# A change to a kernel

A Trainium2 kernel in raw Bass. Each change is traced through the code before it is run; then its result is given, and at the end why.

## The inputs

From the reference program:

~~~python
kernel_name = 'mk_adaln_ffn_d1_seqx_r2_87f809'
~~~

The reference program's inputs, by name, type and shape:

~~~text
x: float32 [32, 128, 2048]
cond_128: float32 [32, 128]
fside_S_0: float32 [128]
L0_cond_weight: float32 [128, 32, 9]
L0_cond_c_weight: float32 [128, 128]
L0_ffn_W_base: float32 [2048, 2048]
L0_ffn_b_base: float32 [2048]
L0_ffn_lora_A: float32 [16, 8, 2048]
L0_ffn_lora_B: float32 [16, 2048, 8]
L0_ffn_router_W: float32 [16, 2048]
L0_ffn_router_b: float32 [16]
L0_ffn_domain_prior: float32 [16]
L0_ffn_active: int32 [4]
~~~

## The kernel

This version passes the check below. Parts that the changes do not touch are left out, as marked.

~~~python
from contextlib import ExitStack
import concourse.bass as bass
from concourse import mybir
ALU = mybir.AluOpType
ACT = mybir.ActivationFunctionType
AX = mybir.AxisListType
F32 = mybir.dt.float32
F16 = mybir.dt.float16
BF16 = mybir.dt.bfloat16
I32 = mybir.dt.int32
ABSMAX = bass.bass_isa.ReduceOp.absmax
P = 128
N = 32
L = 2048
O = 2048
# ... lines 16 to 19 left out
M = L // R
TAP = K + R - 1
OC = 512
NOC = O // OC
KB = L // P
MB = M // P
E = 16
EA = 4
RK = 8
ZR = EA * RK
ZC = ZR + EA
SCALING = 16.0 / 8.0
EPS = 1e-12
EXPONENT = 0x7F800000
TOP = 2.0 ** 13
# ... lines 35 to 43 stand in the diff
        def sb(name, shape, dt):
            return ctx.enter_context(nc.sbuf_tensor(name, shape, dt))
        def sem(name):
            return ctx.enter_context(nc.semaphore(name))
        W16 = sb("W16", [P, (NOC * KB + LAG) * 2 * OC], F16)
        W32 = W16[:, :].bitcast(F32)
        xf = sb("xf", [P, G, M], F32)
        xh = sb("xh", [P, 2, G, M + 2], F16)
        hs = sb("hs", [P, 2, OC], F32)
# ... lines 53 to 65 stand in the diff
        cst = sb("cst", [P, 16], F32)
        cmx = sb("cmx", [P, 16], F32)
        wmx = sb("wmx", [P, NOC, KB], F32)
        junk = sb("junk", [P, 2, OC], BF16)
        wam = sb("wam", [P, NOC, 2], F32)
# ... lines 71 to 80 stand in the diff
        actf = sb("actf", [P, 4, EA], F32)
        jrow = sb("jrow", [P, EA], F32)
# ... lines 83 to 90 stand in the diff
        early = h16[:, 0, :, :, :].rearrange("p a k c -> p (a k c)").bitcast(F32)
        cT_sb = early[:, 0:N]
        cwT_sb = early[:, N:N + P]
        ctxn = early[0:N, 2 * P:3 * P]
        iot = early[:, 3 * P:4 * P]
        ioti = early[:, 4 * P:5 * P].bitcast(I32)
        cw_sb = early[:, 5 * P:5 * P + CG * K]
        late = W32[:, ((NOC - 1) * KB + LAG) * OC:(NOC * KB + LAG) * OC]
        A_raw = late[:, 0:L]
# ... lines 100 to 113 stand in the diff
        in_cw = sem("in_cw")
        in_A = sem("in_A")
        in_R = sem("in_R")
        in_B = sem("in_B")
        in_rb = sem("in_rb")
        in_b = sem("in_b")
# ... lines 120 to 126 stand in the diff
        prior_ready = sem("prior_ready")
        log_ready = sem("log_ready")
# ... lines 129 to 140 left out
        a_left = sem("a_left")
        a_max = sem("a_max")
        a_allmax = sem("a_allmax")
# ... lines 144 to 156 stand in the diff
        w_allmax = sem("w_allmax")
        w_scale = sem("w_scale")
# ... lines 159 to 162 left out
        xr_in = [sem("xr_in0"), sem("xr_in1")]
# ... lines 164 to 171 left out
        conv_done = sem("conv_done")
        bank_free = sem("bank_free")
# ... lines 174 to 179 stand in the diff
        z_ready = sem("z_ready")
# ... lines 181 to 193 stand in the diff
        def wraw(oc, kb, n=1):
            at = (oc * KB + kb + LAG) * OC
            return W32[:, at:at + n * OC]
        @block.sync
        def _(sp):
            def load_ctx(n):
                row = ctx_rows[n:n + 1, :] if isinstance(n, int) else ctx_rows[bass.ds(n, 1), :]
                sp.dma_start(ctxb[:, :], row.partition_broadcast(P)).then_inc(c_in, 16)
            def load_x(n):
                sp.wait_ge(x_hi, n)
                sp.wait_ge(x_lo, n)
                sp.dma_start(xf[:, :, :], xc[n]).then_inc(x_in, 16)
                load_ctx(n)
            def load_res(n, b):
                sp.dma_start(xres[:, b, :], xr[n]).then_inc(xr_in[b], 16)
            def load_w(oc):
                for q in range(4):
                    sp.dma_start(wraw(oc, 4 * q, 4), wt[oc, :, q * 4 * OC:(q + 1) * 4 * OC]).then_inc(in_W[oc][q], 16)
            sp.dma_start(cw_sb, cw).then_inc(in_cw, 16)
            sp.dma_start(xf[:, :, :], xc[0]).then_inc(x_in, 16)
            sp.wait_ge(t_zeroed, 1)
            for r in range(R):
                sp.dma_start(T32[r * CG:(r + 1) * CG, :, r * CG:(r + K) * CG], wconv).then_inc(in_T, 16)
            sp.dma_start(A_raw, loraA).then_inc(in_A, 16)
            sp.dma_start(R_raw, routerW).then_inc(in_R, 16)
            sp.dma_start(rbp[0:E, 0:2], router_bp).then_inc(in_rb, 16)
            sp.wait_ge(ctx_stored, 16)
            load_ctx(0)
# ... lines 222 to 254 stand in the diff
            with sp.Fori(2, N - 4, 2) as t:
                for b in range(2):
# ... lines 257 to 260 left out
            sp.wait_ge(out_done, 64 * N)
        @block.gpsimd
        def _(pool):
# ... lines 264 to 266 left out
            nc.gpsimd.memset(onesr[:, :], 1.0).then_inc(padded, 1)
            nc.gpsimd.memset(xh[:, :, :, 0:1], 0.0).then_inc(padded, 1)
# ... lines 269 to 276 stand in the diff
                pool.wait_ge(w_allmax, oc + 1)
            pool.wait_ge(c_max, 1)
            nc.gpsimd.partition_all_reduce(cmx[:, 8:11], cmx[:, 0:3], P, ABSMAX).then_inc(c_allmax, 1)
            pool.wait_ge(c_allmax, 1)
            pool.wait_ge(x_max, 1)
            nc.gpsimd.partition_all_reduce(amx[:, 1:2], amx[:, 0:1], P, ABSMAX).then_inc(x_allmax, 1)
            pool.wait_ge(x_allmax, 1)
            all_max(0)
# ... lines 285 to 299 stand in the diff
                pool.wait_ge(x_max, n + 1)
                pool.sem_inc(max_seen, 1)
                nc.gpsimd.partition_all_reduce(amx[:, 1:2], amx[:, 0:1], P, ABSMAX).then_inc(x_allmax, 1)
        @block.scalar
        def _(act):
            act.dma_start(acti[:, :], active.partition_broadcast(P)).then_inc(in_act, 16)
# ... lines 306 to 308 left out
            nc.scalar.copy(ctxn, Z[0:N, 0:P]).then_inc(ctx_left, 1)
            act.wait_ge(ctx_left, 1)
            act.dma_start(ctx_rows, ctxn).then_inc(ctx_stored, 16)
            def split_x(n, b):
                act.wait_ge(x_scale, n + 1)
                nc.scalar.activation(xh[:, 0, :, 1:M + 1], xf[:, :, :], ACT.Copy, scale=sc[:, b, 1:2]).then_inc(x_hi, 1)
            def split_h(n, b, mb):
                act.wait_ge(bank_free, 4 * n + mb + 1 + START_C)
                nc.scalar.activation(h16[:, b, 0, 4 * mb:4 * mb + 4, :].rearrange("p k c -> p (k c)"), hs[:, mb % 2, :],
                                     ACT.Copy, scale=sc[:, b, 2:3]).then_inc(h_hi, 1)
            def split_w(oc, kbs):
                act.wait_ge(w_scale, oc + 1)
                for kb in kbs:
                    if oc * KB + kb >= LAG:
                        act.wait_ge(w_lo, oc * KB + kb - LAG + 1)
                    nc.scalar.activation(wslot(oc, kb, 0), wraw(oc, kb), ACT.Copy, scale=wsc[:, oc, 0:1]).then_inc(w_hi, 1)
            summed = [0]
            def sum_w(oc, qs):
                for q in qs:
                    act.wait_ge(in_W[oc][q], 16)
                    for kb in range(4 * q, 4 * q + 4):
                        summed[0] += 1
                        if summed[0] > 2:
                            act.wait_ge(w_sum, summed[0] - 2)
                        nc.scalar.activation(junk[:, summed[0] % 2, :], wraw(oc, kb), ACT.Abs,
                                             accum_out=wmx[:, oc, kb:kb + 1]).then_inc(w_sum, 1)
            def exp(t):
                act.wait_ge(sm_step, SM_STEPS * t + 4)
# ... lines 337 to 343 stand in the diff
            split_x(0, 0)
            act.wait_ge(prior_ready, 1)
# ... lines 346 to 348 left out
            split_h(0, 0, 1)
            sum_w(0, [2, 3])
# ... lines 351 to 366 stand in the diff
            nc.scalar.activation(A16[:, :, ZR:ZC], AT32[:, :, ZR:ZC], ACT.Copy, scale=cst[:, 4:5]).then_inc(a_hi, 1)
            act.wait_ge(t_lo, 1)
            split_h(1, 1, 0)
# ... lines 370 to 385 stand in the diff
            exp(1)
            sum_w(2, [3])
            split_w(2, range(KB))
            sum_w(3, range(MAX_QUARTERS[3], 3))
# ... lines 390 to 414 left out
        def _(dve):
            step = [0]
            def link(ins):
                step[0] += 1
                ins.then_inc(dve_link, 1)
                dve.wait_ge(dve_link, step[0])
            nc.vector.memset(cmx[:, :], FLOOR).then_inc(y_free, START_Y)
            nc.vector.memset(tmp[:, :], 0.0).then_inc(bank_free, START_C)
# ... lines 423 to 425 left out
            link(nc.vector.tensor_tensor(actf[:, 2, :], actf[:, 0, :], actf[:, 1, :], ALU.add))
            link(nc.vector.tensor_scalar(actf[:, 3, :], actf[:, 2, :], 0.0, float(E - 1), ALU.max, ALU.min))
            dve.wait_ge(iotas, 2)
            link(nc.vector.tensor_scalar(jrow[:, :], actf[:, 3, :], float(RK), None, ALU.mult))
            nc.vector.tensor_copy(iot, ioti)
            link(nc.vector.tensor_copy(pcol[:, :], part[:, :]))
# ... lines 432 to 440 stand in the diff
                nc.vector.tensor_reduce(amx[:, 0:1], xf[:, :, :], AX.XY, ALU.max, apply_absolute_value=True).then_inc(x_max, 1)
            SCALE_STEPS = 5
            def scale_x(n, b):
                def wait(k):
                    dve.wait_ge(scale_step, SCALE_STEPS * n + k)
# ... lines 446 to 448 left out
                nc.vector.tensor_scalar(sc[:, b, 0:1], amx[:, 1:2], FLOOR, None, ALU.max).then_inc(scale_step, 1)
                wait(1)
# ... lines 451 to 453 left out
                nc.vector.tensor_scalar(tmp[:, 2:3], sc[:, b, 0:1], cmx[:, 10:11], cmx[:, 9:10], ALU.mult, ALU.add).then_inc(scale_step, 1)
                wait(2)
# ... lines 456 to 459 left out
                nc.vector.tensor_scalar(tmp[:, 4:5], tmp[:, 1:2], UNTOP, cst[:, 8:9], ALU.mult, ALU.mult).then_inc(scale_step, 1)
                wait(3)
                nc.vector.tensor_scalar(sc[:, b, 3:4], tmp[:, 3:4], TOP, None, ALU.mult).then_inc(scale_step, 1)
                nc.vector.tensor_scalar(tmp[:, 5:6], sc[:, b, 1:2], cst[:, 0:1], None, ALU.mult).then_inc(scale_step, 1)
                wait(5)
                nc.vector.tensor_tensor(sc[:, b, 2:3], tmp[:, 4:5], sc[:, b, 3:4], ALU.mult).then_inc(x_scale, 1)
            def split_x(n, b):
                dve.wait_ge(x_hi, n + 1)
                nc.vector.scalar_tensor_tensor(out=xh[:, 1, :, 1:M + 1], in0=xf[:, :, :], scalar=sc[:, b, 1:2],
                                               in1=xh[:, 0, :, 1:M + 1], op0=ALU.mult, op1=ALU.subtract).then_inc(x_lo, 1)
# ... lines 470 to 492 left out
            def make_scales(lo, hi):
                link(nc.vector.tensor_scalar(cmx[:, 8 + lo:8 + hi], cmx[:, 8 + lo:8 + hi], FLOOR, None, ALU.max))
                nc.vector.tensor_scalar(cst[:, lo:hi].bitcast(I32), cmx[:, 8 + lo:8 + hi].bitcast(I32), EXPONENT, EXPONENT,
                                        ALU.bitwise_and, ALU.bitwise_xor)
                link(nc.vector.tensor_scalar(cst[:, 8 + lo:8 + hi].bitcast(I32), cmx[:, 8 + lo:8 + hi].bitcast(I32), EXPONENT, None,
                                             ALU.bitwise_and))
                nc.vector.tensor_scalar(cst[:, 8 + lo:8 + hi], cst[:, 8 + lo:8 + hi], UNTOP, None, ALU.mult)
                return nc.vector.tensor_scalar(cst[:, lo:hi], cst[:, lo:hi], TOP, None, ALU.mult)
            def max_w(oc, qs):
                for q in qs:
                    dve.wait_ge(in_W[oc][q], 16)
                    nc.vector.tensor_reduce(wmx[:, oc, 4 * q:4 * q + 4], wraw(oc, 4 * q, 4).rearrange("p (k o) -> p k o", k=4), AX.X,
                                            ALU.max, apply_absolute_value=True).then_inc(w_qmax, 1)
            def scale_w(oc):
                maxed = sum(MAX_QUARTERS[0:oc + 1])
                dve.wait_ge(w_qmax, maxed)
                dve.wait_ge(w_sum, KB // 4 * (4 * (oc + 1) - maxed))
                nc.vector.tensor_reduce(wam[:, oc, 0:1], wmx[:, oc, :], AX.X, ALU.max).then_inc(w_max, 1)
# ... lines 511 to 514 left out
                link(nc.vector.tensor_scalar(wsc[:, oc, 1:2].bitcast(I32), wam[:, oc, 1:2].bitcast(I32), EXPONENT, None,
                                             ALU.bitwise_and))
                nc.vector.tensor_scalar(wsc[:, oc, 1:2], wsc[:, oc, 1:2], UNTOP, UNTOP, ALU.mult, ALU.mult)
                nc.vector.tensor_scalar(wsc[:, oc, 0:1], wsc[:, oc, 0:1], TOP, None, ALU.mult).then_inc(w_scale, 1)
            def low_w(oc, kbs):
                dve.wait_ge(w_scale, oc + 1)
                for kb in kbs:
# ... lines 522 to 532 stand in the diff
            max_x(0)
            dve.wait_ge(ctx_left, 1)
            nc.vector.tensor_reduce(cmx[0:N, 1:2], ctxn, AX.X, ALU.max, apply_absolute_value=True).then_inc(c_max, 1)
            dve.wait_ge(c_allmax, 1)
            make_scales(0, 3).then_inc(c_scale, 1)
# ... lines 538 to 540 left out
            nc.vector.tensor_scalar(rbp[0:E, 1:2], rbp[0:E, 1:2], EPS, None, ALU.add).then_inc(prior_ready, 1)
            dve.wait_ge(t_hi, 1)
            nc.vector.scalar_tensor_tensor(out=T16[:, 1, :, :], in0=T32, scalar=cst[:, 0:1],
                                           in1=T16[:, 0, :, :], op0=ALU.mult, op1=ALU.subtract).then_inc(t_lo, 1)
# ... lines 545 to 549 left out
            nc.vector.tensor_scalar(rpbc, rpbc, rbp[0:E, 3:4], None, ALU.add).then_inc(rpb_ready, 1)
# ... lines 551 to 559 left out
            low_w(0, range(KB // 2, 3 * KB // 4))
            scale_x(1, 1)
            scale_ctx(1)
            low_w(0, range(3 * KB // 4, KB))
            split_x(1, 1)
# ... lines 565 to 574 stand in the diff
            stage_h(1, 2)
            split_h(1, 1, 1)
            dve.wait_ge(a_hi, 2)
            nc.vector.scalar_tensor_tensor(out=A16[:, :, ZC:ZC + ZR], in0=AT32[:, :, 0:ZR], scalar=cst[:, 3:4],
                                           in1=A16[:, :, 0:ZR], op0=ALU.mult, op1=ALU.subtract).then_inc(a_lo, 1)
            nc.vector.scalar_tensor_tensor(out=A16[:, :, ZC + ZR:2 * ZC], in0=AT32[:, :, ZR:ZC], scalar=cst[:, 4:5],
                                           in1=A16[:, :, ZR:ZC], op0=ALU.mult, op1=ALU.subtract).then_inc(a_lo, 1)
# ... lines 582 to 592 stand in the diff
                def wait(k):
                    dve.wait_ge(sm_step, SM_STEPS * t + k)
                if not (isinstance(t, int) and t == 0):
                    dve.wait_ge(z_ready, t)
                dve.wait_ge(z_done, t + 1)
                nc.vector.tensor_scalar(yinv[:, b, 4:5], sc[:, b, 4:5], cst[:, 12:13], UNTOP, ALU.mult, ALU.mult)
                zb = bank[:, 0:2 * ZC]
                nc.vector.tensor_copy(zs[:, ZC:2 * ZC], zb[:, ZC:2 * ZC]).then_inc(sm_step, 1)
                wait(1)
                nc.vector.tensor_tensor(zs[:, 0:ZC], zb[:, 0:ZC], zs[:, ZC:2 * ZC], ALU.add).then_inc(sm_step, 1)
                wait(2)
                nc.vector.scalar_tensor_tensor(out=sm[:, 0:4], in0=zs[:, ZR:ZC], scalar=yinv[:, b, 4:5], in1=bias4[:, :],
                                               op0=ALU.mult, op1=ALU.add).then_inc(sm_step, 1)
                wait(3)
                nc.vector.tensor_reduce(sm[:, 4:5], sm[:, 0:4], AX.X, ALU.max, negate=True).then_inc(sm_step, 1)
                dve.wait_ge(sm_exp, t + 1)
                nc.vector.reciprocal(sm[:, 13:14], sm[:, 12:13]).then_inc(sm_step, 1)
# ... lines 610 to 687 stand in the diff
                    tile(t + b, b, True, True)
# ... lines 689 to 691 left out
        def _(pe):
            def conv(n, mb, free):
                pe.wait_ge(bank_free, free)
                for g in range(G):
                    o = C[mb % 2][:, g * P:(g + 1) * P]
                    for a in range(3):
                        for xp, wp in ((0, 0), (0, 1), (1, 0)):
                            mm = nc.tensor.matmul(o, xh[:, xp, g, mb * P + 2 - a:mb * P + 2 - a + P],
                                                  T16[:, wp, g, a * P:(a + 1) * P],
                                                  start=(a == 0 and xp == 0 and wp == 0), stop=(a == 2 and xp == 1))
                mm.then_inc(conv_done, 1)
            def z_products(b, kb, zbank):
                zb = zbank[:, 0:2 * ZC]
                nc.tensor.matmul(zb, h16[:, b, 0, kb, :], A16[:, kb, :], start=kb == 0, stop=False)
                return nc.tensor.matmul(zb[:, 0:ZC], h16[:, b, 1, kb, :], A16[:, kb, 0:ZC], start=False, stop=kb == KB - 1)
            def products(b, oc, bank, fresh=False, zbank=None):
                for kb in range(KB):
                    if fresh:
                        pe.wait_ge(w_lo, oc * KB + kb + 1)
# ... lines 711 to 729 stand in the diff
            nc.tensor.matmul(Z[0:N, 0:P], onesr[:, 0:N], biasr[:, :], start=False, stop=True).then_inc(ctx_made, 1)
            pe.wait_ge(sel_ready, 1)
            pe.wait_ge(in_A, 16)
            def picked(kb):
# ... lines 734 to 740 stand in the diff
            pe.wait_ge(t_lo, 1)
            pe.wait_ge(x_lo, 1)
            for mb in range(MB):
                conv(0, mb, mb + 1)
            pick_a(range(3 * KB // 4, KB))
            pe.wait_ge(in_R, 16)
            for kb in range(KB):
                mm = nc.tensor.matmul(picked(kb)[:, ZR:ZC], R_raw[:, kb * P:(kb + 1) * P], selr[0:E, :], start=True, stop=True)
            mm.then_inc(a_picked, 1)
# ... lines 750 to 757 stand in the diff
            pe.wait_ge(a_lo, 2)
            pe.wait_ge(bias4_left, 1)
# ... lines 760 to 825 stand in the diff
            tile(N - 2, 0, True)
            tile(N - 1, 1, False)
_OUT = (N, P, L)
def kernel(**inputs):
# ... lines 830 to 833 left out
    arrays = {
        "xc": i["x"].reshape(N, G, CG, M, R).transpose(0, 4, 2, 1, 3).reshape(N, P, G, M),
        "xr": i["x"],
        "wconv": i["L0_cond_weight"].reshape(G, CG, CG, K)[:, :, :, ::-1].transpose(2, 0, 3, 1).reshape(CG, G, K * CG),
        "ctx_w": np.concatenate([i["cond_128"].T, i["L0_cond_c_weight"].T], 1),
        "bias": i["fside_S_0"].reshape(1, P),
        "cw": i["L0_cond_weight"].reshape(P, CG * K),
        "wt": i["L0_ffn_W_base"].reshape(NOC, OC, MB, P, R).transpose(0, 3, 2, 4, 1).reshape(NOC, P, KB * OC),
# ... lines 842 to 848 stand in the diff
    arrays = {k: np.ascontiguousarray(v) for k, v in arrays.items()}
# ... lines 850 to 854 left out
~~~

## The check

Each version is built for the chip and then run in the instruction-level simulator with its race detector on. The run must end, and the outputs must be finite and agree with the reference within bounds. A version can fail by a data race, a semaphore race, a deadlock, NaN or inf, wrong values, a read of memory that it has not written, or a refusal by the build. The simulator fills memory that was never written with NaN and refuses most reads of bytes that still belong to an earlier tile. The race detector takes semaphore waits and drains, with what follows from them, as order. Queue order serves between TensorE's matmuls and transposes, except in the row-tile case below; on another engine it does not order a compute instruction's write after an earlier compute instruction's read, whatever the distance. It also counts as data races, when nothing orders them, two engines on one PSUM bank and 32-partition quadrant, reads included; two matmuls from different row tiles of one tiling mode into one bank and quadrant; and two Pool instructions in which different Q7 cores both read or both write the same 16 partitions, the cores being counted from each operand's start partition. A wait on an engine's compute instruction covers its earlier compute instructions. Most reads of SBUF or PSUM bytes last written under another tensor's name are refused, padding included.

## Change 1, to the kernel above

~~~diff
--- before.py
+++ after.py
@@ -35,9 +35,10 @@
 UNTOP = 2.0 ** -14
 FLOOR = 2.0 ** -40
 LAG = 4
+HUGE = 3e38
 START_C = 2
 START_Y = NOC
-SM_STEPS = 10
+SM_STEPS = 14
 def adaln_ffn(nc, xc, xr, wconv, ctx_w, bias, cw, wt, loraA, routerW, loraB, b_base, router_bp, active, out):
     ctx_rows = nc.dram_tensor("ctx_rows", (N, P), F32).ap()
     with ExitStack() as ctx:
@@ -53,13 +54,14 @@
         h16 = sb("h16", [P, 2, 2, KB, P], F16)
         T16 = sb("T16", [P, 2, G, TAP * CG], F16)
         A16 = sb("A16", [P, KB, 2 * ZC], F16)
-        Bs = sb("Bs", [P, 2, O], BF16)
+        B16 = sb("B16", [3 * ZR, O], F16)
+        biasb = sb("biasb", [P, O], F32)
         xres = sb("xres", [P, 2, O], F32)
         ctxb = sb("ctxb", [P, P], F32)
         ctxs = sb("ctxs", [P, P], F32)
-        identb = sb("identb", [P, P], BF16)
-        zcat = sb("zcat", [P, 2, 2 * P], BF16)
-        zT = sb("zT", [P, 2, 2 * P], BF16)
+        ident = sb("ident", [P, P], F16)
+        zcat = sb("zcat", [P, 2, P], F16)
+        zT = sb("zT", [P, 2, P], F16)
         sc = sb("sc", [P, 2, 8], F32)
         tmp = sb("tmp", [P, 8], F32)
         yinv = sb("yinv", [P, 2, 8], F32)
@@ -71,10 +73,10 @@
         wsc = sb("wsc", [P, NOC, 2], F32)
         amx = sb("amx", [P, 2], F32)
         zs = sb("zs", [P, 2 * ZC], F32)
-        zr = sb("zr", [P, 2, ZR], F32)
-        sm = sb("sm", [P, 24], F32)
-        sel = sb("sel", [P, ZR], F32)
-        selb = sb("selb", [P, ZR], BF16)
+        zr = sb("zr", [P, ZR], F32)
+        sm = sb("sm", [P, 26], F32)
+        sel = sb("sel", [P, 3 * ZR], F32)
+        picks = sb("picks", [P, 2], F32)
         selr = sb("selr", [P, EA], F32)
         acti = sb("acti", [P, EA], I32)
         part = sb("part", [P, 1], I32)
@@ -83,8 +85,6 @@
         pcol = sb("pcol", [P, 1], F32)
         rbp = sb("rbp", [P, 4], F32)
         bias4 = sb("bias4", [P, EA], F32)
-        braw = sb("braw", [P, 2, O // P], F32)
-        bpart = sb("bpart", [P, 3, O // P], BF16)
         onesr = sb("onesr", [1, P], F32)
         biasr = sb("biasr", [1, P], F32)
         T32 = h16[:, 1, :, :, :].rearrange("p a k c -> p (a k c)").bitcast(F32)[:, 0:G * TAP * CG].rearrange("p (g c) -> p g c", g=G)
@@ -100,14 +100,12 @@
         R_raw = late[0:E, L:2 * L]
         AT32 = late[:, 2 * L:2 * L + KB * ZC].rearrange("p (k c) -> p k c", k=KB)
         rpbc = late[0:E, 2 * L + KB * ZC:2 * L + KB * ZC + P]
-        BP = [late[:, 5 * L // 2 + i * O // 2:5 * L // 2 + (i + 1) * O // 2].bitcast(BF16) for i in range(3)]
         B_raw = xres[:, 1, :]
-        B_rest = xres[:, 0, :]
         Y = [ctx.enter_context(nc.psum_tensor(f"Y{i}", [P, OC], F32)) for i in range(NOC)]
         C = [ctx.enter_context(nc.psum_tensor(f"C{i}", [P, OC], F32)) for i in range(2)]
         Z = ctx.enter_context(nc.psum_tensor("Z", [P, OC], F32))
         Z1 = ctx.enter_context(nc.psum_tensor("Z1", [P, OC], F32))
-        Q = Z1[:, :].bitcast(BF16)
+        Q = Z1[:, :].bitcast(F16)
         in_act = sem("in_act")
         in_ctx = sem("in_ctx")
         in_T = sem("in_T")
@@ -120,7 +118,6 @@
         in_W = [[sem(f"in_W{i}_{q}") for q in range(4)] for i in range(NOC)]
         iotas = sem("iotas")
         padded = sem("padded")
-        bs_zeroed = sem("bs_zeroed")
         t_zeroed = sem("t_zeroed")
         dve_link = sem("dve_link")
         sel_ready = sem("sel_ready")
@@ -144,13 +141,12 @@
         a_scale = sem("a_scale")
         a_hi = sem("a_hi")
         a_lo = sem("a_lo")
-        b_part = sem("b_part")
-        b_rest = sem("b_rest")
-        bias_part = sem("bias_part")
-        bias_rows = sem("bias_rows")
         b_picked = sem("b_picked")
-        b_left = sem("b_left")
-        b_scaled = sem("b_scaled")
+        b_max = sem("b_max")
+        b_allmax = sem("b_allmax")
+        b_scale = sem("b_scale")
+        b_hi = sem("b_hi")
+        b_lo = sem("b_lo")
         w_sum = sem("w_sum")
         w_qmax = sem("w_qmax")
         w_max = sem("w_max")
@@ -174,6 +170,7 @@
         h_hi = sem("h_hi")
         h_lo = sem("h_lo")
         z_done = sem("z_done")
+        l_undo = sem("l_undo")
         first_undo = sem("first_undo")
         sm_step = sem("sm_step")
         sm_exp = sem("sm_exp")
@@ -181,13 +178,17 @@
         z_turned = sem("z_turned")
         zT_ready = sem("zT_ready")
         y_done = sem("y_done")
+        l_done = sem("l_done")
+        l_free = sem("l_free")
+        biased = sem("biased")
         y_free = sem("y_free")
         out_done = sem("out_done")
         block = ctx.enter_context(nc.Block())
         FIRST = [(0, 0), (1, 0), (0, 1), (1, 1), (0, 2), (1, 2), (0, 3), (1, 3)]
-        FIRST_BANK = {(0, 0): Y[0], (1, 0): C[0], (0, 1): Y[1], (1, 1): C[1], (0, 2): Y[2], (1, 2): Z, (0, 3): Y[3], (1, 3): Y[3]}
-        MAX_QUARTERS = [2, 2, 1, 1]
-        B_BANK = [(Y[2], Y[3]), (Y[1], Z1), (Y[2], Y[3]), (Y[1], C[1])]
+        L_FIRST = [C[0], C[1], Z, C[0], C[1], Z, Y[0], Y[1]]
+        L_BANK = [C[0], C[1], C[0], Z]
+        MAX_QUARTERS = [2, 1, 1, 1]
+        B_BANK = [Y[2], Y[3], C[0], C[1]]
         def wslot(oc, kb, half):
             at = ((oc * KB + kb) * 2 + half) * OC
             return W16[:, at:at + OC]
@@ -222,33 +223,35 @@
             load_w(0)
             load_x(1)
             sp.dma_start(B_raw, loraB).then_inc(in_B, 16)
-            sp.dma_start(braw[:, 0, :], b_base).then_inc(in_b, 16)
+            sp.dma_start(biasb[:, :], b_base.partition_broadcast(P)).then_inc(in_b, 16)
             load_w(1)
             load_w(2)
+            load_res(0, 0)
+            sp.wait_ge(b_picked, NOC)
+            load_res(1, 1)
             load_x(2)
             sp.wait_ge(a_lo, 2)
-            sp.wait_ge(b_picked, NOC)
             load_w(3)
-            load_res(0, 0)
-            load_res(1, 1)
-            def store(t, b, oc, left):
-                sp.wait_ge(y_free, left + START_Y)
+            load_x(3)
+            for t in range(2):
+                sp.wait_ge(y_free, START_Y + 7 + t)
+                sp.wait_ge(l_free, NOC * (t + 1))
+                sp.wait_ge(biased, t + 1)
+                sp.dma_start(out[t], xres[:, t, :]).then_inc(out_done, 64)
+                sp.wait_ge(out_done, 64 * (t + 1))
+                load_res(t + 2, t)
+            load_x(4)
+            def store(t, b, oc):
+                sp.wait_ge(y_free, 4 * t + oc + 1 + START_Y)
+                sp.wait_ge(l_free, 4 * t + oc + 1)
                 sp.dma_start(out[t, :, oc * OC:(oc + 1) * OC], xres[:, b, oc * OC:(oc + 1) * OC]).then_inc(out_done, 16)
-            for i, (t, oc) in enumerate(FIRST):
-                if i == 7:
-                    load_x(3)
-                store(t, t, oc, i + 1)
-            load_x(4)
-            sp.wait_ge(out_done, 16 * len(FIRST))
-            load_res(2, 0)
-            load_res(3, 1)
             def tile(t, b, more_x, more_res):
-                store(t, b, 0, 4 * t + 1)
-                store(t, b, 1, 4 * t + 2)
+                store(t, b, 0)
+                store(t, b, 1)
                 if more_x:
                     load_x(t + 3)
-                store(t, b, 2, 4 * t + 3)
-                store(t, b, 3, 4 * t + 4)
+                store(t, b, 2)
+                store(t, b, 3)
                 if more_res:
                     sp.wait_ge(out_done, 64 * (t + 1))
                     load_res(t + 2, b)
@@ -269,8 +272,6 @@
             nc.gpsimd.memset(xh[:, :, :, M + 1:M + 2], 0.0).then_inc(padded, 1)
             nc.gpsimd.memset(zcat[:, :, :], 0.0).then_inc(padded, 1)
             pool.wait_ge(padded, 4)
-            nc.gpsimd.memset(Bs[ZR * 2:P, 1, :], 0.0).then_inc(bs_zeroed, 1)
-            pool.wait_ge(bs_zeroed, 1)
             def all_max(oc):
                 pool.wait_ge(w_max, oc + 1)
                 nc.gpsimd.partition_all_reduce(wam[:, oc, 1:2], wam[:, oc, 0:1], P, ABSMAX).then_inc(w_allmax, 1)
@@ -285,15 +286,12 @@
             pool.wait_ge(x_max, 2)
             nc.gpsimd.partition_all_reduce(amx[:, 1:2], amx[:, 0:1], P, ABSMAX).then_inc(x_allmax, 1)
             pool.wait_ge(x_allmax, 2)
-            pool.wait_ge(b_part, 1)
-            nc.gpsimd.tensor_tensor(B_rest, B_raw, BP[0], ALU.subtract).then_inc(b_rest, 1)
-            pool.wait_ge(b_rest, 1)
             pool.wait_ge(a_max, 1)
             nc.gpsimd.partition_all_reduce(cmx[:, 11:13], cmx[:, 3:5], P, ABSMAX).then_inc(a_allmax, 1)
             pool.wait_ge(a_allmax, 1)
-            pool.wait_ge(b_part, 2)
-            nc.gpsimd.tensor_tensor(BP[2], B_rest, BP[1], ALU.subtract).then_inc(b_rest, 1)
-            pool.wait_ge(b_rest, 2)
+            pool.wait_ge(b_max, 1)
+            nc.gpsimd.partition_all_reduce(cmx[:, 13:14], cmx[:, 5:6], P, ABSMAX).then_inc(b_allmax, 1)
+            pool.wait_ge(b_allmax, 1)
             for oc in range(1, NOC):
                 all_max(oc)
             with pool.Fori(2, N, 1) as n:
@@ -337,7 +335,7 @@
                 nc.scalar.activation(sm[:, 8:12], sm[:, 0:4], ACT.Exp, bias=sm[:, 4:5], accum_out=sm[:, 12:13]).then_inc(sm_exp, 1)
             def copy_zT(t, b, turned):
                 act.wait_ge(z_turned, turned)
-                nc.scalar.copy(zT[:, b, :], Q[:, b * 2 * P:(b + 1) * 2 * P]).then_inc(zT_ready, 1)
+                nc.scalar.copy(zT[:, b, :], Q[:, b * P:(b + 1) * P]).then_inc(zT_ready, 1)
             act.wait_ge(c_scale, 1)
             act.wait_ge(in_T, 16 * R)
             nc.scalar.activation(T16[:, 0, :, :], T32, ACT.Copy, scale=cst[:, 0:1]).then_inc(t_hi, 1)
@@ -351,16 +349,13 @@
             split_h(0, 0, 2)
             split_h(0, 0, 3)
             split_w(0, range(3 * KB // 4))
-            act.wait_ge(in_B, 16)
-            nc.scalar.copy(BP[0], B_raw).then_inc(b_part, 1)
             split_w(0, range(3 * KB // 4, KB))
             split_x(1, 1)
             act.wait_ge(a_picked, 3)
             for i in range(2):
                 nc.scalar.copy(AT32[:, i * KB // 2:(i + 1) * KB // 2, :],
                                Y[i + 1][:, 0:KB // 2 * ZC].rearrange("p (k c) -> p k c", c=ZC)).then_inc(a_left, 1)
-            act.wait_ge(b_rest, 1)
-            nc.scalar.copy(BP[1], B_rest).then_inc(b_part, 1)
+            sum_w(1, [1])
             sum_w(1, [2])
             act.wait_ge(a_scale, 1)
             nc.scalar.activation(A16[:, :, 0:ZR], AT32[:, :, 0:ZR], ACT.Copy, scale=cst[:, 3:4]).then_inc(a_hi, 1)
@@ -370,16 +365,11 @@
             split_h(1, 1, 1)
             split_h(1, 1, 2)
             split_h(1, 1, 3)
+            act.wait_ge(b_picked, NOC)
+            act.wait_ge(b_scale, 1)
             for oc in range(NOC):
-                act.wait_ge(b_picked, oc + 1)
-                o = slice(oc * OC, (oc + 1) * OC)
-                nc.scalar.mul(Bs[:, 0, o], B_BANK[oc][0][:, :], SCALING).then_inc(b_left, 1)
-                nc.scalar.mul(Bs[0:2 * ZR, 1, o], B_BANK[oc][1][0:2 * ZR, :], SCALING).then_inc(b_left, 1)
+                nc.scalar.activation(B16[:, oc * OC:(oc + 1) * OC], B_BANK[oc][0:3 * ZR, :], ACT.Copy, scale=cst[0:3 * ZR, 5:6]).then_inc(b_hi, 1)
             sum_w(1, [3])
-            act.wait_ge(bias_part, 1)
-            act.wait_ge(bs_zeroed, 1)
-            for i in range(3):
-                act.dma_start(Bs[2 * ZR + i:2 * ZR + i + 1, 1, :], bpart[:, i, :]).then_inc(bias_rows, 16)
             exp(0)
             split_w(1, range(KB))
             sum_w(2, range(MAX_QUARTERS[2], 3))
@@ -432,9 +422,11 @@
             for j in range(EA):
                 ins = nc.vector.tensor_scalar(sel[:, RK * j:RK * j + RK], iot[:, 0:RK], jrow[:, j:j + 1], None, ALU.add)
             link(ins)
-            link(nc.vector.tensor_scalar(sel[:, :], sel[:, :], pcol[:, 0:1], None, ALU.is_equal))
-            nc.vector.tensor_copy(selb[:, :], sel[:, :])
-            nc.vector.tensor_scalar(identb[:, :], iot, pcol[:, 0:1], None, ALU.is_equal)
+            link(nc.vector.tensor_scalar(sel[:, 0:ZR], sel[:, 0:ZR], pcol[:, 0:1], None, ALU.is_equal))
+            nc.vector.tensor_copy(sel[:, ZR:3 * ZR].rearrange("p (n c) -> p n c", n=2),
+                                  sel[:, 0:ZR].rearrange("p (o c) -> p o c", o=1).to_broadcast([P, 2, ZR]))
+            nc.vector.tensor_reduce(picks[:, 0:1], sel[:, 0:ZR], AX.X, ALU.max)
+            nc.vector.tensor_scalar(ident[:, :], iot, pcol[:, 0:1], None, ALU.is_equal)
             nc.vector.tensor_scalar(selr[:, :], actf[:, 3, :], pcol[:, 0:1], None, ALU.is_equal).then_inc(sel_ready, 1)
             def max_x(n):
                 dve.wait_ge(x_in, 16 * (n + 1))
@@ -522,11 +514,6 @@
                     dve.wait_ge(w_hi, oc * KB + kb + 1)
                     nc.vector.scalar_tensor_tensor(out=wslot(oc, kb, 1), in0=wraw(oc, kb), scalar=wsc[:, oc, 0:1],
                                                    in1=wslot(oc, kb, 0), op0=ALU.mult, op1=ALU.subtract).then_inc(w_lo, 1)
-            def scale_b(oc):
-                dve.wait_ge(b_left, 2 * NOC)
-                dve.wait_ge(bias_rows, 48)
-                nc.vector.tensor_scalar(Bs[:, :, oc * OC:(oc + 1) * OC], Bs[:, :, oc * OC:(oc + 1) * OC], wsc[:, oc, 0:1], None,
-                                        ALU.mult).then_inc(b_scaled, 1)
             dve.wait_ge(in_cw, 16)
             nc.vector.tensor_reduce(cmx[:, 0:1], cw_sb, AX.X, ALU.max, apply_absolute_value=True)
             nc.vector.tensor_reduce(cmx[:, 2:3], cw_sb, AX.X, ALU.add, apply_absolute_value=True)
@@ -565,10 +552,15 @@
             dve.wait_ge(a_left, 2)
             nc.vector.tensor_reduce(cmx[:, 3:4], AT32[:, :, 0:ZR], AX.XY, ALU.max, apply_absolute_value=True)
             nc.vector.tensor_reduce(cmx[:, 4:5], AT32[:, :, ZR:ZC], AX.XY, ALU.max, apply_absolute_value=True).then_inc(a_max, 1)
+            dve.wait_ge(in_B, 16)
+            link(nc.vector.tensor_reduce(picks[:, 1:2], B_raw, AX.X, ALU.max, apply_absolute_value=True))
+            nc.vector.tensor_scalar(cmx[:, 5:6], picks[:, 1:2], HUGE, picks[:, 0:1], ALU.min, ALU.mult).then_inc(b_max, 1)
             dve.wait_ge(a_allmax, 1)
             make_scales(3, 5).then_inc(a_scale, 1)
             stage_h(1, 0)
             stage_h(1, 1)
+            dve.wait_ge(b_allmax, 1)
+            make_scales(5, 6).then_inc(b_scale, 1)
             dve.wait_ge(bias4_made, 1)
             nc.vector.tensor_copy(bias4[:, :], Z[:, 0:EA]).then_inc(bias4_left, 1)
             split_h(1, 1, 0)
@@ -582,11 +574,11 @@
             stage_h(1, 3)
             split_h(1, 1, 2)
             split_h(1, 1, 3)
-            dve.wait_ge(in_b, 16)
-            link(nc.vector.tensor_copy(bpart[:, 0, :], braw[:, 0, :]))
-            link(nc.vector.tensor_tensor(braw[:, 1, :], braw[:, 0, :], bpart[:, 0, :], ALU.subtract))
-            link(nc.vector.tensor_copy(bpart[:, 1, :], braw[:, 1, :]))
-            nc.vector.tensor_tensor(bpart[:, 2, :], braw[:, 1, :], bpart[:, 1, :], ALU.subtract).then_inc(bias_part, 1)
+            for oc in range(NOC):
+                o = slice(oc * OC, (oc + 1) * OC)
+                dve.wait_ge(b_hi, oc + 1)
+                nc.vector.scalar_tensor_tensor(out=B16[ZR:2 * ZR, o], in0=B_BANK[oc][ZR:2 * ZR, :], scalar=cst[ZR:2 * ZR, 5:6],
+                                               in1=B16[ZR:2 * ZR, o], op0=ALU.mult, op1=ALU.subtract).then_inc(b_lo, 1)
             max_w(1, range(MAX_QUARTERS[1]))
             scale_w(1)
             def softmax(t, b, bank=Z):
@@ -610,78 +602,125 @@
                 wait(5)
                 nc.vector.tensor_scalar(sm[:, 16:20], sm[:, 8:12], sm[:, 13:14], cst[:, 11:12], ALU.mult, ALU.mult).then_inc(sm_step, 1)
                 wait(6)
-                nc.vector.tensor_tensor(zr[:, 0, :].rearrange("p (j r) -> p j r", j=EA), zs[:, 0:ZR].rearrange("p (j r) -> p j r", j=EA),
+                nc.vector.tensor_tensor(zr[:, :].rearrange("p (j r) -> p j r", j=EA), zs[:, 0:ZR].rearrange("p (j r) -> p j r", j=EA),
                                         sm[:, 16:20].rearrange("p (j o) -> p j o", o=1).to_broadcast([P, EA, RK]), ALU.mult).then_inc(sm_step, 1)
                 wait(7)
-                def put(at, n, src):
-                    return nc.vector.tensor_copy(zcat[:, b, at:at + n * ZR].rearrange("p (n c) -> p n c", n=n),
-                                                 src.rearrange("p (o c) -> p o c", o=1).to_broadcast([P, n, ZR]))
-                put(0, 3, zr[:, 0, :]).then_inc(sm_step, 1)
+                nc.vector.tensor_reduce(sm[:, 20:21], zr[:, :], AX.X, ALU.max, apply_absolute_value=True).then_inc(sm_step, 1)
                 wait(8)
-                nc.vector.tensor_tensor(zr[:, 1, :], zr[:, 0, :], zcat[:, b, 0:ZR], ALU.subtract).then_inc(sm_step, 1)
+                nc.vector.tensor_scalar(sm[:, 21:22], sm[:, 20:21], FLOOR, None, ALU.max).then_inc(sm_step, 1)
                 wait(9)
-                put(3 * ZR, 2, zr[:, 1, :]).then_inc(sm_step, 1)
+                nc.vector.tensor_scalar(sm[:, 22:23].bitcast(I32), sm[:, 21:22].bitcast(I32), EXPONENT, EXPONENT,
+                                        ALU.bitwise_and, ALU.bitwise_xor).then_inc(sm_step, 1)
+                nc.vector.tensor_scalar(sm[:, 23:24].bitcast(I32), sm[:, 21:22].bitcast(I32), EXPONENT, None, ALU.bitwise_and).then_inc(sm_step, 1)
                 wait(10)
-                nc.vector.tensor_copy(zcat[:, b, 6 * ZR:6 * ZR + 3], sc[:, b, 3:4].to_broadcast([P, 3]))
-                nc.vector.tensor_tensor(zcat[:, b, 5 * ZR:6 * ZR], zr[:, 1, :], zcat[:, b, 3 * ZR:4 * ZR], ALU.subtract).then_inc(z_ready, 1)
+                nc.vector.tensor_scalar(sm[:, 24:25], sm[:, 22:23], TOP, None, ALU.mult).then_inc(sm_step, 1)
+                wait(11)
+                nc.vector.tensor_scalar(sm[:, 25:26], sm[:, 23:24], UNTOP, cst[:, 13:14], ALU.mult, ALU.mult).then_inc(sm_step, 1)
+                wait(12)
+                nc.vector.tensor_scalar(zcat[:, b, 0:2 * ZR].rearrange("p (n c) -> p n c", n=2),
+                                        zr[:, :].rearrange("p (o c) -> p o c", o=1).to_broadcast([P, 2, ZR]), sm[:, 24:25], None,
+                                        ALU.mult).then_inc(sm_step, 1)
+                wait(13)
+                nc.vector.tensor_scalar(yinv[:, b, 5:6], sm[:, 25:26], sc[:, b, 4:5], UNTOP * SCALING, ALU.mult, ALU.mult).then_inc(l_undo, 1)
+                wait(14)
+                nc.vector.scalar_tensor_tensor(out=zcat[:, b, 2 * ZR:3 * ZR], in0=zr[:, :], scalar=sm[:, 24:25],
+                                               in1=zcat[:, b, 0:ZR], op0=ALU.mult, op1=ALU.subtract).then_inc(z_ready, 1)
             def leave(t, b, oc, bank, done):
                 dve.wait_ge(y_done, done)
                 nc.vector.scalar_tensor_tensor(out=xres[:, b, oc * OC:(oc + 1) * OC], in0=bank[:, :], scalar=yinv[:, b, oc:oc + 1],
                                                in1=xres[:, b, oc * OC:(oc + 1) * OC], op0=ALU.mult, op1=ALU.add).then_inc(y_free, 1)
-            def leave_first(done, number):
-                for i in range(done, done + number):
-                    t, oc = FIRST[i]
-                    leave(t, t, oc, FIRST_BANK[t, oc], i + 1)
+            def add_lora(t, b, oc, bank):
+                dve.wait_ge(l_done, 4 * t + oc + 1)
+                nc.vector.scalar_tensor_tensor(out=xres[:, b, oc * OC:(oc + 1) * OC], in0=bank[:, :], scalar=yinv[:, b, 5:6],
+                                               in1=xres[:, b, oc * OC:(oc + 1) * OC], op0=ALU.mult, op1=ALU.add).then_inc(l_free, 1)
+            def add_bias(b):
+                nc.vector.tensor_tensor(xres[:, b, :], xres[:, b, :], biasb[:, :], ALU.add).then_inc(biased, 1)
+            def first_undo_scales(oc):
+                dve.wait_ge(w_scale, oc + 1)
+                for t in range(2):
+                    nc.vector.tensor_scalar(yinv[:, t, oc:oc + 1], wsc[:, oc, 1:2], sc[:, t, 4:5], None, ALU.mult).then_inc(first_undo, 1)
+            def leave_first(i):
+                t, oc = FIRST[i]
+                dve.wait_ge(first_undo, 2 * (oc + 1))
+                leave(t, t, oc, Y[i % NOC], i + 1)
+            def add_lora_first(k):
+                add_lora(k // NOC, k // NOC, k % NOC, L_FIRST[k])
             dve.wait_ge(padded, 4)
             softmax(0, 0)
             low_w(1, range(KB))
             max_w(2, range(MAX_QUARTERS[2]))
             softmax(1, 1, Z1)
             scale_w(2)
-            low_w(2, range(KB))
             for oc in range(3):
-                scale_b(oc)
-            max_w(3, range(MAX_QUARTERS[3]))
+                first_undo_scales(oc)
             dve.wait_ge(xr_in[0], 16)
             dve.wait_ge(xr_in[1], 16)
+            leave_first(0)
+            leave_first(1)
+            low_w(2, range(KB))
+            leave_first(2)
+            max_w(3, range(MAX_QUARTERS[3]))
+            leave_first(3)
             scale_w(3)
-            dve.wait_ge(w_scale, NOC)
-            for t in range(2):
-                nc.vector.tensor_scalar(yinv[:, t, 0:4], wsc[:, :, 1], sc[:, t, 4:5], None, ALU.mult).then_inc(first_undo, 1)
-            low_w(3, range(KB))
-            scale_b(3)
+            first_undo_scales(3)
+            low_w(3, range(KB // 2))
+            leave_first(4)
+            dve.wait_ge(y_free, START_Y + 3)
+            add_lora_first(0)
+            add_lora_first(1)
+            dve.wait_ge(y_free, START_Y + 5)
+            add_lora_first(2)
+            low_w(3, range(KB // 2, KB))
             max_x(2)
-            dve.wait_ge(first_undo, 2)
-            leave_first(0, 1)
+            leave_first(5)
             scale_x(2, 0)
             scale_ctx(2)
-            leave_first(1, 3)
+            for k in (3, 4, 5):
+                if k == 4:
+                    dve.wait_ge(y_free, START_Y + 4)
+                add_lora_first(k)
             split_x(2, 0)
-            leave_first(4, 3)
+            leave_first(6)
+            dve.wait_ge(y_free, START_Y + 7)
+            dve.wait_ge(l_free, 6)
+            add_bias(0)
             conv_half(2, 0, 0)
             conv_half(2, 0, 1)
             max_x(3)
             scale_x(3, 1)
             scale_ctx(3)
             split_x(3, 1)
-            leave_first(7, 1)
+            add_lora_first(6)
+            leave_first(7)
+            dve.wait_ge(y_free, START_Y + 8)
+            add_lora_first(7)
+            dve.wait_ge(l_free, 8)
+            add_bias(1)
             def tile(t, b, conv, split):
-                dve.wait_ge(y_free, 4 * t + START_Y)
+                dve.wait_ge(l_free, 4 * t)
                 nc.vector.tensor_scalar(yinv[:, b, 0:4], wsc[:, :, 1], sc[:, b, 4:5], None, ALU.mult)
                 softmax(t, b)
                 if conv:
                     conv_half(t + 1, 1 - b, 0)
+                dve.wait_ge(xr_in[b], 8 * (t - b) + 16)
+                add_bias(b)
+                dve.wait_ge(biased, t + 1)
+                leave(t, b, 0, Y[0], 4 * t + 1)
+                if conv:
                     conv_half(t + 1, 1 - b, 1)
+                leave(t, b, 1, Y[1], 4 * t + 2)
+                dve.wait_ge(y_free, 4 * t + 1 + START_Y)
+                add_lora(t, b, 0, L_BANK[0])
                 if split:
                     max_x(t + 2)
-                dve.wait_ge(xr_in[b], 8 * (t - b) + 16)
-                leave(t, b, 0, Y[0], 4 * t + 1)
-                leave(t, b, 1, Y[1], 4 * t + 2)
-                if split:
                     scale_x(t + 2, b)
                     scale_ctx(t + 2)
                     split_x(t + 2, b)
                 leave(t, b, 2, Y[2], 4 * t + 3)
+                dve.wait_ge(y_free, 4 * t + 3 + START_Y)
+                for oc in range(1, NOC):
+                    add_lora(t, b, oc, L_BANK[oc])
+                dve.wait_ge(l_free, 4 * t + 4)
                 leave(t, b, 3, Y[3], 4 * t + 4)
             with dve.Fori(2, N - 2, 2) as t:
                 for b in range(2):
@@ -711,19 +750,17 @@
                     hh, hl = h16[:, b, 0, kb, :], h16[:, b, 1, kb, :]
                     nc.tensor.matmul(bank[:, :], hh, wslot(oc, kb, 0), start=kb == 0, stop=False)
                     nc.tensor.matmul(bank[:, :], hh, wslot(oc, kb, 1), start=False, stop=False)
-                    nc.tensor.matmul(bank[:, :], hl, wslot(oc, kb, 0), start=False, stop=False)
+                    my = nc.tensor.matmul(bank[:, :], hl, wslot(oc, kb, 0), start=False, stop=kb == KB - 1)
                     if zbank is not None:
                         mm = z_products(b, kb, zbank)
+                my.then_inc(y_done, 1)
                 if zbank is not None:
                     mm.then_inc(z_done, 1)
-            def turn(t, b, ready):
+            def turn(b, ready):
                 pe.wait_ge(z_ready, ready)
-                for i in range(2):
-                    mm = nc.tensor.transpose(Q[:, (2 * b + i) * P:(2 * b + i + 1) * P], zcat[:, b, i * P:(i + 1) * P], identb[:, :])
-                mm.then_inc(z_turned, 1)
+                nc.tensor.transpose(Q[:, b * P:(b + 1) * P], zcat[:, b, :], ident[:, :]).then_inc(z_turned, 1)
             def lora(b, oc, bank):
-                nc.tensor.matmul(bank[:, :], zT[:, b, 0:P], Bs[:, 0, oc * OC:(oc + 1) * OC], start=False, stop=False)
-                nc.tensor.matmul(bank[:, :], zT[:, b, P:2 * P], Bs[:, 1, oc * OC:(oc + 1) * OC], start=False, stop=True).then_inc(y_done, 1)
+                nc.tensor.matmul(bank[:, :], zT[0:3 * ZR, b, :], B16[:, oc * OC:(oc + 1) * OC], start=True, stop=True).then_inc(l_done, 1)
             pe.wait_ge(in_ctx, 32)
             pe.wait_ge(padded, 1)
             nc.tensor.matmul(Z[0:N, 0:P], cT_sb, cwT_sb, start=True, stop=False)
@@ -734,7 +771,7 @@
                 return Y[1 + kb // 8][:, (kb % 8) * ZC:(kb % 8 + 1) * ZC]
             def pick_a(kbs):
                 for kb in kbs:
-                    mm = nc.tensor.matmul(picked(kb)[:, 0:ZR], A_raw[:, kb * P:(kb + 1) * P], sel[:, :], start=True, stop=True)
+                    mm = nc.tensor.matmul(picked(kb)[:, 0:ZR], A_raw[:, kb * P:(kb + 1) * P], sel[:, 0:ZR], start=True, stop=True)
                 mm.then_inc(a_picked, 1)
             pick_a(range(3 * KB // 4))
             pe.wait_ge(padded, 3)
@@ -750,8 +787,18 @@
             pe.wait_ge(rpb_ready, 1)
             pe.wait_ge(ctx_left, 1)
             nc.tensor.matmul(Z[:, 0:EA], rpbc, selr[0:E, :], start=True, stop=True).then_inc(bias4_made, 1)
+            def first(i, fresh=False):
+                t, oc = FIRST[i]
+                if i >= NOC:
+                    pe.wait_ge(y_free, i + 1)
+                products(t, oc, Y[i % NOC], fresh=fresh, zbank=Z1 if i == 1 else None)
             pe.wait_ge(h_lo, 4)
-            products(0, 0, FIRST_BANK[0, 0], fresh=True)
+            first(0, fresh=True)
+            pe.wait_ge(in_B, 16)
+            pe.wait_ge(a_left, 2)
+            for oc in range(NOC):
+                nc.tensor.matmul(B_BANK[oc][0:3 * ZR, :], sel[:, :], B_raw[:, oc * OC:(oc + 1) * OC],
+                                 start=True, stop=True).then_inc(b_picked, 1)
             pe.wait_ge(x_lo, 2)
             for mb in range(MB):
                 conv(1, mb, MB + mb + 1)
@@ -760,66 +807,61 @@
             for kb in range(KB):
                 mm = z_products(0, kb, Z)
             mm.then_inc(z_done, 1)
-            pe.wait_ge(b_rest, 2)
-            pe.wait_ge(a_left, 2)
-            for oc in range(NOC):
-                if oc >= 2:
-                    pe.wait_ge(b_left, 2 * (oc - 1))
-                if oc == 3:
-                    pe.wait_ge(bank_free, 2 * MB + START_C)
-                for bank, parts in zip(B_BANK[oc], ((0, 1, 2, 0), (1, 0))):
-                    for i, p in enumerate(parts):
-                        mm = nc.tensor.matmul(bank[i * ZR:(i + 1) * ZR, :], selb[:, :], BP[p][:, oc * OC:(oc + 1) * OC],
-                                              start=True, stop=True)
-                mm.then_inc(b_picked, 1)
             pe.wait_ge(h_lo, 8)
-            pe.wait_ge(bank_free, 2 * MB + START_C)
-            pe.wait_ge(b_left, 4)
-            products(1, 0, FIRST_BANK[1, 0], zbank=Z1)
-            pe.wait_ge(b_left, 2 * NOC)
-            products(0, 1, FIRST_BANK[0, 1], fresh=True)
-            products(1, 1, FIRST_BANK[1, 1])
-            turn(0, 0, 2)
-            turn(1, 1, 2)
-            products(0, 2, FIRST_BANK[0, 2], fresh=True)
+            first(1)
+            pe.wait_ge(b_lo, NOC)
+            first(2, fresh=True)
+            first(3)
+            turn(0, 2)
+            turn(1, 2)
+            first(4, fresh=True)
             pe.wait_ge(zT_ready, 2)
-            pe.wait_ge(b_scaled, 3)
-            for t, oc in FIRST[0:5]:
-                lora(t, oc, FIRST_BANK[t, oc])
-            products(1, 2, FIRST_BANK[1, 2])
-            lora(1, 2, FIRST_BANK[1, 2])
-            products(0, 3, FIRST_BANK[0, 3], fresh=True)
-            pe.wait_ge(b_scaled, 4)
-            lora(0, 3, FIRST_BANK[0, 3])
+            def lora_first(k):
+                if k >= 3:
+                    pe.wait_ge(l_free, k - 2)
+                lora(k // NOC, k % NOC, L_FIRST[k])
+            for k in (0, 1, 2):
+                lora_first(k)
+            first(5)
+            for k in (3, 4, 5):
+                lora_first(k)
+            first(6, fresh=True)
+            pe.wait_ge(y_free, START_Y + 6)
+            for k in (6, 7):
+                lora_first(k)
             pe.wait_ge(x_lo, 3)
-            pe.wait_ge(y_free, 4 + START_Y)
+            pe.wait_ge(l_free, 5)
             for mb in range(MB):
                 conv(2, mb, 2 * MB + mb + 1)
-            pe.wait_ge(y_free, 7 + START_Y)
-            products(1, 3, FIRST_BANK[1, 3])
-            lora(1, 3, FIRST_BANK[1, 3])
+            first(7)
             def tile(t, b, more):
                 def chunk(oc):
                     pe.wait_ge(y_free, 4 * t + oc + 1)
                     products(b, oc, Y[oc], zbank=Z if oc == 0 else None)
                 pe.wait_ge(h_lo, 4 * (t + 1))
+                pe.wait_ge(l_free, 4 * t)
                 chunk(0)
                 if more:
                     pe.wait_ge(x_lo, t + 2)
                     conv(t + 1, 0, 4 * (t + 1) + 1)
                     conv(t + 1, 1, 4 * (t + 1) + 2)
                 chunk(1)
-                turn(t, b, t + 1)
+                turn(b, t + 1)
                 if more:
                     conv(t + 1, 2, 4 * (t + 1) + 3)
                     conv(t + 1, 3, 4 * (t + 1) + 4)
                 pe.wait_ge(zT_ready, t + 1)
-                lora(b, 0, Y[0])
-                lora(b, 1, Y[1])
+                if more:
+                    pe.wait_ge(bank_free, START_C + 4 * (t + 1) + 3)
+                lora(b, 0, L_BANK[0])
                 chunk(2)
-                lora(b, 2, Y[2])
+                if more:
+                    pe.wait_ge(bank_free, START_C + 4 * (t + 1) + 4)
+                lora(b, 1, L_BANK[1])
+                pe.wait_ge(l_free, 4 * t + 1)
+                lora(b, 2, L_BANK[2])
+                lora(b, 3, L_BANK[3])
                 chunk(3)
-                lora(b, 3, Y[3])
             with pe.Fori(2, N - 2, 2) as t:
                 for b in range(2):
                     tile(t + b, b, True)
@@ -842,7 +884,7 @@
         "loraA": i["L0_ffn_lora_A"].reshape(E * RK, MB, P, R).transpose(0, 1, 3, 2).reshape(E * RK, L),
         "routerW": i["L0_ffn_router_W"].reshape(E, MB, P, R).transpose(0, 1, 3, 2).reshape(E, L),
         "loraB": i["L0_ffn_lora_B"].transpose(0, 2, 1).reshape(E * RK, O),
-        "b_base": i["L0_ffn_b_base"].reshape(P, O // P),
+        "b_base": i["L0_ffn_b_base"].reshape(1, O),
         "router_bp": np.stack([i["L0_ffn_router_b"], i["L0_ffn_domain_prior"]], 1),
         "active": i["L0_ffn_active"].reshape(1, EA),
     }
~~~

### Trace

1. The diff in order.
 - Constants: `HUGE`, `SM_STEPS` 10 to 14.
 - Buffers: `Bs`, `braw`, `bpart` and the BP views go. `B16` [96, 2048] F16, `biasb` [128, 2048] F32, `ident`, `picks` and smaller `zcat`, `zT`, `zr` come.
 - Semaphores: `b_part`, `b_rest`, `bias_part`, `bias_rows`, `b_left`, `b_scaled` and `bs_zeroed` go. `b_max`, `b_allmax`, `b_scale`, `b_hi`, `b_lo`, `l_undo`, `l_done`, `l_free` and `biased` come.
 - Banks: `B_BANK = [Y[2], Y[3], C[0], C[1]]`, `L_FIRST`, `L_BANK`; `MAX_QUARTERS` becomes [2, 1, 1, 1].
 - Sync: bias broadcast into `biasb`; `load_res(0, 0)` and `load_res(1, 1)` move earlier; the first two tiles are stored whole.
 - Pool: the subtractions go, one reduction of `cmx[:, 5:6]` comes.
 - ACT: B is scaled into `B16`; `sum_w(1, [1])` is added; the bias DMAs go.
 - DVE: max of `B_raw`, low half of B, a longer softmax, `add_lora`, `add_bias`, `leave_first` one by one.
 - PE: `y_done` moves to the products, lora gets its own bank, the B picks move ahead of `conv(1)`.
 - Host: `b_base` is reshaped to (1, O).

2. Counts. `sum_w` for oc 1 now covers quarters 1, 2 and 3, and `max_w` quarter 0. `scale_w(1)` has `maxed` = 3 and wants `w_sum` 4 * (8 - 3) = 20; oc 0 gives 8 and oc 1 gives 12, so 20 is met. In softmax, `sm_step` increments come to 4, then reciprocal 5, weights 6, `zr` 7, max 8, floor 9, two exponent ops 11 (with `wait(10)` between nothing that needs only one), TOP 12, UNTOP 13, `zcat` 14. The printed waits therefore need a closer look: does `wait(10)` cover both exponent ops?

3. The numbering is resolved as follows. `zs` low is 1, `zs` sum 2, bias 3, max 4, reciprocal 5, weights 6, `zr` 7, absmax 8, floor 9, exponents 10 and 11, TOP 12, UNTOP 13, `zcat` 14. `wait(10)` precedes the TOP op, which reads `sm[:, 22:23]`, the tenth increment. `wait(11)` precedes the UNTOP op reading `sm[:, 23:24]`, the eleventh. `wait(12)` precedes the `zcat` write, `wait(13)` the `yinv` write, `wait(14)` the last. Total 14 equals `SM_STEPS`. This closes.

4. `B_raw` is `xres[:, 1, :]`. Its readers are the PE picks (`sel[:, :], B_raw[...]`, incrementing `b_picked`) and, newly, DVE: `link(nc.vector.tensor_reduce(picks[:, 1:2], B_raw, AX.X, ...))`. The next writer is Sync's `load_res(1, 1)`, which fills `xres[:, 1, :]` after only `sp.wait_ge(b_picked, NOC)`. Does `b_picked` say anything about the DVE read?

5. PE reaches the picks after `first(0, fresh=True)` (its last `w_lo` wait is 16), `in_B` and `a_left` 2. DVE gives `w_lo` 16 in `low_w(0, range(3 * KB // 4, KB))`, then does `split_x(1, 1)`, waits `a_left` 2, makes two reductions of `AT32`, waits `in_B`, and only then reads `B_raw`. None of the PE waits needs anything DVE does after that read. Sync's earlier waits (`x_hi`, `x_lo` 1, `ctx_stored`) are older still. `b_max`, which follows the read, is waited on by Pool alone, and `a_lo`, which would cover it, is waited on by Sync later, before `load_w(3)`. So the DMA write into `xres[:, 1, :]` and the DVE read of the same bytes are unordered. Before the change, `b_picked` followed `b_rest` 2, so the Pool reader was covered. This is a write-after-read race.

6. `biasb` is filled by `sp.dma_start(biasb[:, :], b_base.partition_broadcast(P)).then_inc(in_b, 16)`. The diff removes `dve.wait_ge(in_b, 16)` together with the `bpart` block. The new reader is `add_bias`, whose callers wait on `y_free`, `l_free` or `xr_in` only. Could another DMA's wait stand in for it? The Trainium skill's DMA page says nothing orders two DMAs, even of one queue, except the completion semaphore of the first. DVE's waits on `in_W` and `xr_in` therefore do not cover `in_b`. No printed line waits on `in_b`; a second unordered pair follows, a read of `biasb` against its load.

7. `B_BANK[2]` and `B_BANK[3]` are C[0] and C[1]. PE writes B there and goes straight on to `conv(1, mb, MB + mb + 1)`, with MB = 4 (from `2 * MB + mb + 1` against `4 * (t + 1) + 1`). `conv(1, 0)` wants `bank_free` 5 and `conv(1, 1)` wants 6; START_C 2 plus four stages of sample 0 gives 6, and `h_lo` 4 has been passed. So both run at once and overwrite B with `start=True`. When does ACT read B?

8. ACT's B16 loop stands after `split_h(1, 1, 3)`, whose `bank_free` wait is 4 + 3 + 1 + 2 = 10, thus after all of `conv(1)`. C[0] and C[1] then hold convolution sums of sample 1. That is ordered, so it is no race, but columns 1024 to 2047 of `B16` come from the wrong data. The operands were scaled so that their maxima lie near 2^14, so sums of about 2^27 times `cst[:, 5:6]` overflow F16 for any ordinary B. The low half then subtracts an infinity, and lora sums opposite infinities. NaN or inf would follow in the outputs, if the run got so far.

9. Other banks. `picked` uses Y[1] and Y[2]; `a_left` 2 stands before the B picks into Y[2]. `first(1)` writes Y[1], already emptied. `first(2)` writes Y[2] after `pe.wait_ge(b_lo, NOC)`. ACT and DVE read the same B bank in turn, through `b_hi`. `lora_first(6)` takes Y[0] after `y_free` START_Y + 6, past the leave of FIRST[4] (fifth) and, for Y[1], FIRST[5] (sixth). These close.

10. Deadlock. `first(7)` wants `y_free` 8, that is four leaves, and DVE does the fourth before `scale_w(3)`. `conv(2)` wants `l_free` 5; DVE's k = 4 needs `l_done` 5, and PE's k = 4 needs `l_free` 2, which DVE gives after `leave_first(4)`. Sync's `load_x(3)` needs `x_lo` 3, ahead of the first stores, so DVE's `max_x(3)` is fed. No cycle appears. New matmuls use F16 with F16 and F32 with F32, and `B16[ZR:2 * ZR]` and its bank both start at partition 32, so nothing for the build to refuse is seen.

11. Ranking. Three faults stand: the DMA over `B_raw` against the DVE maximum, the unguarded `biasb`, and the overwritten C banks. The first is unordered on every schedule and its two accesses come early, with the DVE read ahead of `b_scale`, which the overflowing B16 copy must wait for. The detector is expected to report that race on `xres[:, 1, :]` first, with non-finite values as the second possibility.

Verdict before the run: it fails with a data race (chance of passing: 2 in 100).

### Result

The version failed with a data race.

~~~text
RaceCondition: Single-core race (core 0)
WRITE(xres) without proper synchronization with prior op READ(xres) which is DVE instruction #94, but this WRITE is only synchronized with DVE instructions through #90. The current op is SDMA packets on HWDGE queue of SP (qSPDynamicHW) engines 0,1,2,3,4,5,6,7,8,9,10,11,12,13,14,15 (#27 on engine 0).
Prior Instruction I-916 : DVE TensorReduce wait:S[in_B]>=16 out=[dt.float32@picks_set+1:[[2, 128], [1, 1]]] in=[dt.float32@xres_set+2048:[[4096, 128], [1, 2048]]] op=AluOpType.max axis=AxisListType.X apply_absolute_value=True  update:S[dve_link]++1
Current Instruction I-84 :  SP DMACopy wait:S[b_picked]>=4 out=[dt.float32@xres_set+2048:[[4096, 128], [1, 2048]]] in=[dt.float32@xr_set+262144:[[2048, 128], [1, 2048]]] queue=qSPDynamicHW mode=Copy oob_is_err=True cce_op=AluOpType.bypass single_packet=False ant_dge_precooked=True  update:S[xr_in1]+=16
~~~

## Trying a fix

Step 5: I-84 is `load_res(1, 1)`, counting only `b_picked`; I-916, the `picks` maximum, is DVE #94, past #90. Sync needs `b_max`. Also mended: steps 6 to 8 (`in_b`; `B_BANK` off C, `b_lo` before `first(1)`), and `add_lora_first(3)` unordered before `leave_first(6)`, needing `l_free` 4.

~~~diff
--- before.py
+++ after.py
@@ -189,5 +189,5 @@
         L_BANK = [C[0], C[1], C[0], Z]
         MAX_QUARTERS = [2, 1, 1, 1]
-        B_BANK = [Y[2], Y[3], C[0], C[1]]
+        B_BANK = [Y[2], Y[3], Y[1], Z1]
         def wslot(oc, kb, half):
             at = ((oc * KB + kb) * 2 + half) * OC
@@ -229,4 +229,5 @@
             load_res(0, 0)
             sp.wait_ge(b_picked, NOC)
+            sp.wait_ge(b_max, 1)
             load_res(1, 1)
             load_x(2)
@@ -656,4 +657,5 @@
             dve.wait_ge(xr_in[0], 16)
             dve.wait_ge(xr_in[1], 16)
+            dve.wait_ge(in_b, 16)
             leave_first(0)
             leave_first(1)
@@ -681,4 +683,5 @@
                 add_lora_first(k)
             split_x(2, 0)
+            dve.wait_ge(l_free, 4)
             leave_first(6)
             dve.wait_ge(y_free, START_Y + 7)
@@ -809,6 +812,6 @@
             mm.then_inc(z_done, 1)
             pe.wait_ge(h_lo, 8)
+            pe.wait_ge(b_lo, NOC)
             first(1)
-            pe.wait_ge(b_lo, NOC)
             first(2, fresh=True)
             first(3)
~~~

`b_max` follows the maximum, so its wait orders the DMA. Y[1] is empty after `a_left` 2 and Z1 is unused until `first(1)`, which now waits until B has left. DVE gives `b_lo` 4 after `split_h(1, 1, 3)` and before `softmax(0, 0)`, so no cycle arises. `in_b` is loaded early; `l_free` 4 is already issued by DVE. The remaining risk is a hidden fault in left-out ACT lines or in the new loop. A pass is likely. Chance of passing: 76 in 100.

The patched version passed the check.

The run confirms that the patch cures the reported race; it was not run on a chip. No run tested a hunk alone. The cause counts step 6 as a fault, but `xr_in[0]` already covers the bias load, so `dve.wait_ge(in_b, 16)` is spare order. The wait on `b_lo` has to stand before `first(1)` with the new banks, because `first(1)` writes both Y[1] and Z1. The wider change stays.

## Why change 1 failed

The deciding rule, from the check's text, is that a wait covers a compute instruction's read only if the counted increment stands on that instruction or on a later compute instruction of its engine, or follows one of these through waits or drains. Before the change `B_raw` was read by ACT's copy into `BP[0]`, Pool's subtraction and nothing on DVE; `b_part` and `b_rest` led both reads to PE's picks.

A run on a chip can go wrong: the Trainium skill's architecture page calls unsynchronised concurrent access to one memory a real hazard, and residual data in the maximum could give B a wrong scale. That outcome is not run on a chip.

The trace in hindsight. Steps 4 and 5 decided it.

Step 6 is false: "DVE's waits on `in_W` and `xr_in` therefore do not cover `in_b`". `add_bias(0)` follows `dve.wait_ge(xr_in[0], 16)`, and `load_res(0, 0)` is a later 128-partition load on the same SP queue. The Trainium skill's DMA page gives such a load 16 engines and lets each engine's increment land only after that engine's earlier writes, those into `biasb` included.

Step 11's "Three faults stand" therefore counts one that is not there. It also omits one: `add_lora_first(3)` and `leave_first(6)` both read and write `xres[:, 0, 3 * OC:4 * OC]` on DVE with no printed wait that orders them. By the check's rule queue order does not serve there; the patched version waits for `l_free` 4, though no run tested that alone.

The overwritten C banks of steps 7 and 8 hold by the code, and the patched version takes B off them. Step 8's overflow is a guess, not run.

To carry over. When a change adds a reader of a staging buffer or moves its refill earlier, check that the refill's waits cover every reader, not only the one whose semaphore they name.
